# A change to a kernel

A Trainium2 kernel in raw Bass. Each change is traced through the code before it is run; then its result is given, and at the end why.

## The inputs

From the reference program:

~~~python
kernel_name = 'mk_seq_preln_d1_jaxref_r4_e22d92'
~~~

The reference program's inputs, by name, type and shape:

~~~text
L0_attn_x: float32 [4, 2048, 256]
L0_attn_mask: int32 [4, 512]
L0_attn_Wq: float32 [256, 256]
L0_attn_bq: float32 [256]
L0_attn_Wk: float32 [256, 256]
L0_attn_bk: float32 [256]
L0_attn_Wv: float32 [256, 256]
L0_attn_bv: float32 [256]
L0_attn_Wo: float32 [256, 256]
L0_attn_bo: float32 [256]
L0_ffn_router_w: float32 [8, 256]
L0_ffn_w1: float32 [8, 512, 256]
L0_ffn_b1: float32 [8, 512]
L0_ffn_w2: float32 [8, 256, 512]
L0_ffn_b2: float32 [8, 256]
~~~

## The kernel

This version passes the check below. Parts that the changes do not touch are left out, as marked.

~~~python
import math
from contextlib import ExitStack
import concourse.bass as bass
from concourse import mybir
F32, F16, BF16 = mybir.dt.float32, mybir.dt.float16, mybir.dt.bfloat16
I32, U32 = mybir.dt.int32, mybir.dt.uint32
ACT = mybir.ActivationFunctionType
ALU = mybir.AluOpType
AX = mybir.AxisListType
P = 128
B, S, D = 4, 2048, 256
H, HD = 16, 16
E, F = 8, 512
T = B * S
C = 128
STEPS = S // C
KC = D // P
VC = HD + 1
HC = H // KC
PAIRS = H // 2
STACK = 3 * 2 * HD
FC = F // P
MT = 256
CAP = T + MT
UNITS = (2 * T + E * (P - 1)) // P
# ... lines 26 to 32 stand in the diff
DUMMY_UNITS = 4 * MT
DUMMY = E * CAP
ROWS = DUMMY + E * MT
ROW = D + 4
TOKEN, PROB1, PROB2, FIRST = range(D, ROW)
WS = 16.0
QS = 0.5
EPS = 1e-5
DEN_EPS = 1e-6 * QS * QS
C_IDENT, C_IOTA8, C_CAPS, C_TRI8, C_TILES = 0, 128, 136, 144, 208
C_POW, C_LN, C_PAD = 280, 284, 285
PADS = 2 * (E + 1)
C_TOKEN, C_END = C_PAD + PADS, C_PAD + PADS + STEPS * B
BR = 32
H_TRI, H_ONES, H_END = 0, 128, 256
B_IDENT, B_MASK, B_BLOCK, B_END = 0, P, P + C, P + C + KC * HC * VC
def constants():
# ... lines 50 to 60 left out
    f[:, C_TOKEN:] = p[:, None] + (C * np.arange(STEPS)[:, None] + S * np.arange(B)).reshape(-1)
# ... lines 62 to 69 left out
def build(nc, x, wqkvo, bqk, bv, bo, rw, w1, b1, w2, b2, cf, ch, cb, out):
    qk_dram = nc.dram_tensor("qk_parts", (2, 2, 4, P, B * C), F16, kind="Internal").ap()
    xg_dram = nc.dram_tensor("expert_in", (ROWS, ROW), F32, kind="Internal").ap()
    x_steps = x.rearrange("(b i p) d -> i p b d", b=B, p=C)
    out_steps = out[0:T].rearrange("(b i p) d -> i p b d", b=B, p=C)
    with ExitStack() as ctx:
        def sem(name):
            return ctx.enter_context(nc.semaphore(name))
        def sb(name, shape, dt, where=ctx):
            return where.enter_context(nc.sbuf_tensor(name, shape, dt))
# ... lines 80 to 82 left out
        was = sb("was", [P, 2, 4, KC, D], F16)
# ... lines 84 to 86 left out
        b1s = sb("b1s", [P, E * FC], F32)
        table = sb("table", [1, 2, NS], I32)
        warm = sb("warm", [P, 1], F32)
        tile_expert = sb("tile_expert", [P, NS], F32)
        pads = sb("pads", [P, 2, ROW], F32)
        dummy_token = sb("dummy_token", [P, 2 * E], F32)
        att = ExitStack()
# ... lines 94 to 104 left out
        bvs = sb("bvs", [P, D], F32, att)
        boh = sb("boh", [2 * BR, D], F16, att)
        rws = sb("rws", [P, KC, E], F32, att)
        w1raw = sb("w1raw", [P, F], F32, att)
        xs = sb("xs", [P, B, D], F32, att)
        xr = sb("xr", [P, 2, B, D], F32, att)
# ... lines 111 to 119 left out
        xn = sb("xn", [P, B, D], F32, att)
# ... lines 121 to 123 left out
        kn = sb("kn", [P, B, D], F32, att)
        state = sb("state", [P, B, KC, HC * VC], F32, att)
        ut = sb("ut", [P, 2, KC * HC * VC], F32, att)
        rden = sb("rden", [P, 2, H], F32, att)
        at = sb("at", [P, D], F32, att)
        aT = sb("aT", [P, 2, KC, C], F16, att)
        x1 = sb("x1", [P, B, D], F32, att)
        xn2 = sb("xn2", [P, 2, B, ROW], F32, att)
        xn2T = sb("xn2T", [P, 2, KC, C], F32, att)
        lg = sb("lg", [P, B, E], F32, att)
        mx = sb("mx", [P, B, 8], F32, att)
        ix = sb("ix", [P, B, 8], U32, att)
        pd = sb("pd", [P, B], F32, att)
        one_exp = sb("one_exp", [P, B, 3], F32, att)
        oh = sb("oh", [P, B, 2, E], F32, att)
        cnt = sb("cnt", [P, B, E], F16, att)
        base = sb("base", [P, E], F32, att)
        sel = sb("sel", [P, B, 2, E], F32, att)
# ... lines 142 to 148 stand in the diff
        tiles_f, chain_f = rows8(chain_f[:, 0:7 * E]), chain_f[:, 7 * E:]
        tiles_i, chain_f = rows8(chain_f[:, 0:3 * E].bitcast(I32)), chain_f[:, 3 * E:]
        uptos, chain_f = rows8(chain_f[:, 0:3 * E]), chain_f[:, 3 * E:]
        past, chain_f = rows8(chain_f[:, 0:6 * E]), chain_f[:, 6 * E:]
        upto, chain_f = rows8(chain_f[:, 0:E * E]), chain_f[:, E * E:]
        upto_pair, chain_f = chain_f[:, 0:E + 1], chain_f[:, E + 1:]
        ninth, sums, first_i, to_turn = chain_f[:, 0:2], chain_f[:, 2:8], chain_f[:, 8:11].bitcast(I32), chain_f[:, 11:17]
        experts_wide = lt[:].rearrange("p a n -> p (a n)")[:, 0:2 * P].rearrange("p (a n) -> p a n", a=2)
        moe = ExitStack()
        w2s = sb("w2s", [P, 2, E, FC, D], F16, moe)
        w2raw = sb("w2raw", [P, E, FC, D], F32, moe)
        b2s = sb("b2s", [P, E, D], F32, moe)
        xg = sb("xg", [P, 2, 2, ROW], F32, moe)
        gT = sb("gT", [P, 2, 2, KC * MT], F16, moe)
        g = sb("g", [P, 2, FC, MT], F32, moe)
        ghl = sb("ghl", [P, 2, 2, FC, MT], F16, moe)
        yt = sb("yt", [P, 2, 2, D], F32, moe)
        either = sb("either", [P, 2, 2], F32, moe)
        row_prob = sb("row_prob", [P, NT, 2], F32, moe)
        row_token = sb("row_token", [P, NT, 2], I32, moe)
        to_token = sb("to_token", [P, 2, 2], I32, moe)
        settled = sb("settled", [1, 2, FULL], I32, moe)
# ... lines 171 to 184 left out
        route_bank = lambda c, b: [pR, pS[0], pS[1], pF[0]][b] if c == STEPS + 1 else pR
        route_copy = lambda c, b: xn[:, b] if c == STEPS + 1 else xn2T[:, b % 2].rearrange("p k n -> p (k n)")
# ... lines 187 to 207 left out
        xT_ps, xT_hi, xT_lo = sem("xT_ps"), sem("xT_hi"), sem("xT_lo")
        qk_ps, qk_neg, qk_lin, qk_f = sem("qk_ps"), sem("qk_neg"), sem("qk_lin"), sem("qk_f")
        qk_hi, qk_lo, q_out, k_out = sem("qk_hi"), sem("qk_lo"), sem("q_out"), sem("k_out")
        stack_in = [sem("stack_in0"), sem("stack_in1")]
        v_ps, v_done, v_hi, v_lo = sem("v_ps"), sem("v_done"), sem("v_hi"), sem("v_lo")
        kn_ps, kn_done = sem("kn_ps"), sem("kn_done")
        sc_ps, sc_hi, sc_lo = sem("sc_ps"), sem("sc_hi"), sem("sc_lo")
        o_ps, den_add, den_rec, at_done = sem("o_ps"), sem("den_add"), sem("den_rec"), sem("at_done")
        u_ps, ut_done, state_new = sem("u_ps"), sem("ut_done"), sem("state_new")
        aT_ps, aT_hi, aT_lo, wo_ps = sem("aT_ps"), sem("aT_hi"), sem("aT_lo"), sem("wo_ps")
        x1_done, x1_out = sem("x1_done"), sem("x1_out")
        xn2_done, xn2T_ps, xn2T_done, lg_ps = sem("xn2_done"), sem("xn2T_ps"), sem("xn2T_done"), sem("lg_ps")
        rt = sem("rt")
        top_exp = sem("top_exp")
        cnt_done, pos_ps = sem("cnt_done"), sem("pos_ps")
# ... lines 223 to 229 stand in the diff
            return 2 * j + c, j + c // 2
        END = STEPS + 3
        def iterations(engine, body):
            body(0, 0)
            body(0, 1, back=False)
            body(0, 1, front=False)
            for c in range(2, END):
                body(0, c)
        def real(j, c):
            return not isinstance(j, int) or 0 <= c < STEPS
        xg_in = [sem("xg_in0"), sem("xg_in1")]
        w2_in = [sem(f"w2_in{n}") for n in range(E // 2)]
        b2_in, w2_hi, w2_lo = sem("b2_in"), sem("w2_hi"), sem("w2_lo")
        gt_ps, gt_hi, gt_lo, h_ps = sem("gt_ps"), sem("gt_hi"), sem("gt_lo"), sem("h_ps")
        gelu, g_hi, g_lo, y_ps = sem("gelu"), sem("g_hi"), sem("g_lo"), sem("y_ps")
        which, meta, y_biased, y_done = sem("which"), sem("meta"), sem("y_biased"), sem("y_done")
# ... lines 246 to 248 left out
        W2Q = 4
        W2E = E // W2Q
# ... lines 251 to 253 left out
        def tiles(engine, body, first=-2):
            for c in range(first, LEAD):
                body(0, c)
            with engine.Fori(0, (FULL - PRE - 2) // 2) as j:
                for c in (LEAD, LEAD + 1):
# ... lines 259 to 263 left out
        def is_lead(j, c):
            return isinstance(j, int) and c < LEAD
        def is_split(j, c):
            return is_lead(j, c) and c >= PRE
        def halves(j, c):
            return 1 if is_split(j, c) and c == PRE else 2
        def slots(j, c):
            if is_split(j, c):
                p = c - PRE
# ... lines 273 to 276 left out
        def parts_of(j, c):
            if is_lead(j, c):
                return sum(parts(n) for n in range(c + 1))
            return 2 * j + c + 1 - LEAD + parts_of(0, LEAD - 1)
        def loaded(j, c):
            if is_lead(j, c):
                return 16 * sum(parts(n) for n in range(c % 2, c + 1, 2))
            return 16 * (j + (c - LEAD) // 2 + 1) + loaded(0, LEAD - 2 + c % 2)
# ... lines 285 to 290 left out
        def done_of(j, c):
            return 2 * (2 * j + c) + 2 - (not is_lead(j, c) or c >= PRE)
        def added_of(j, c):
            return ADDED0 + 32 * (j + c // 2 + 1) - 16 * (c % 2 == 0 and (not is_lead(j, c) or c >= PRE))
        def feature_rows(m, par):
            return qf[:, par, m] if m < 2 else kf[:, m - 2]
        def carry_wait(engine):
            engine.sem_inc(passed[engine.engine], 1)
        block = ctx.enter_context(nc.Block())
        @block.sync
        def _(sp):
# ... lines 302 to 305 left out
            sp.dma_start(bvs[:], bv.partition_broadcast(P)).then_inc(consts_in, 16)
            sp.dma_start(bos[:], bo.partition_broadcast(P)).then_inc(consts_in, 16)
# ... lines 308 to 310 left out
            def body(j, c, front=True, back=True):
# ... lines 312 to 315 left out
                if nx:
                    sp.wait_ge(xn_done, 4 * i + 4)
                    sp.dma_start(xs[:], x_steps[bass.ds(i + 1, 1)].rearrange("i p b d -> p (i b) d")).then_inc(x_in, 16)
                if ro:
                    sp.wait_ge(x1_done, 4 * r + 4)
                    sp.dma_start(out_steps[bass.ds(r, 1)].rearrange("i p b d -> p (i b) d"), x1[:]).then_inc(x1_out, 16)
                if fr:
                    par = c % 2
                    sp.dma_start(xr[:, par], x_steps[bass.ds(i, 1)].rearrange("i p b d -> p (i b) d")).then_inc(xr_in[par], 16)
# ... lines 325 to 334 left out
                    for t, sent in enumerate((q_out, k_out)):
# ... lines 336 to 338 left out
                        if t == 0 and c >= 2:
                            sp.wait_ge(sc_ps, 16 * (i - 1))
# ... lines 341 to 352 left out
                if c == 1 and front:
                    sp.wait_ge(w1_lo, 1)
                    sp.dma_start(w1raw[:], w1[:, F:2 * F]).then_inc(w1_in, 16)
                if fr and nx and c > 0:
                    sp.wait_ge(w1_lo, i + 1)
                    sp.dma_start(w1raw[:], w1[:, bass.ds(i * F + F, F)]).then_inc(w1_in, 16)
                if c == 2:
                    sp.wait_ge(pads_set, 4)
                    for n in range(E):
                        sp.dma_start(xg_dram[DUMMY + n * MT:DUMMY + (n + 1) * MT].rearrange("(s p) d -> p s d", p=P),
                                     pads[:]).then_inc(pads_out, 16)
                        sp.dma_start(out[T + (n + 1) * MT:T + (n + 2) * MT].rearrange("(s p) d -> p s d", p=P),
                                     pads[:, :, 0:D]).then_inc(spare_out, 16)
                if c == 3:
                    sp.wait_ge(pads_out, 16 * E)
# ... lines 368 to 394 stand in the diff
                if not is_tile(j, c):
                    return
# ... lines 397 to 408 stand in the diff
                for h, row in enumerate(rows):
                    part = xg[:, c % 2, h:h + 1] if is_split(j, c) else xg[:, c % 2]
                    sp.dma_start(part, xg_dram[bass.ds(row, size), :].rearrange("(s p) d -> p s d", p=P)).then_inc(xg_in[c % 2], 16)
            tiles(sp, load, 0)
        @block.tensor
        def _(pe):
            def split3(out, lhs, rhs, n, parts=((0, 0), (0, 1), (1, 0)), low_wait=None, go_on=False):
                terms = [(a, b_, k) for a, b_ in parts for k in range(n)]
                for t, (a, b_, k) in enumerate(terms):
                    if low_wait and t == 2 * n:
                        pe.wait_ge(*low_wait)
                    mm = nc.tensor.matmul(out, lhs(a, k), rhs(b_, k), start=(t == 0 and not go_on), stop=(t == len(terms) - 1))
                return mm
            def body(j, c, front=True, back=True):
                i, _ = front_of(j, c)
# ... lines 424 to 458 left out
                def values(n):
# ... lines 460 to 462 left out
                    for b in (2 * n, 2 * n + 1):
                        mm = split3(pF[n][:, (b % 2) * D:(b % 2 + 1) * D], lambda a, k: xT[:, a, k, b * C:(b + 1) * C],
                                    lambda a, k: was[:, a, 2, k], KC)
                    mm.then_inc(v_ps, 1)
                def k_rows(n):
# ... lines 468 to 473 left out
                    for b in (2 * n, 2 * n + 1):
                        for k in range(KC):
                            c0 = (b % 2) * D + k * P
                            mm = nc.tensor.transpose(pU[:, c0:c0 + P], kf[:, k, b * C:(b + 1) * C], ident)
                    mm.then_inc(kn_ps, 1)
                def scores(b, n):
# ... lines 480 to 482 left out
                    if not fr and b == 0 and n >= 2:
                        pe.wait_ge(v_done, min(2 * (c + 1), 2 * STEPS))
# ... lines 485 to 493 left out
                    mm.then_inc(sc_ps, 1)
                def attend(b):
# ... lines 496 to 512 left out
                    mm.then_inc(o_ps, 1)
# ... lines 514 to 519 left out
                    mm.then_inc(u_ps, 1)
# ... lines 521 to 526 left out
                def out_project(s, b):
# ... lines 528 to 533 left out
                    nc.tensor.matmul(pA[:, D:2 * D], chs[0:2 * BR, H_ONES:H_ONES + P], boh[:], start=True, stop=False)
                    split3(pA[:, D:2 * D], lambda a, k: aT[:, a, k], lambda a, k: was[:, a, 3, k], KC, go_on=True).then_inc(wo_ps, 1)
                def route_transpose(b):
                    g = 4 * r + b
                    pe.wait_ge(xn2_done, g + 1)
# ... lines 539 to 574 left out
                if c == STEPS + 1:
# ... lines 576 to 582 left out
                if sc and c != STEPS + 1:
                    route_positions()
                if c == STEPS + 1:
                    out_project(r, 3)
                    idle_products(12)
# ... lines 588 to 617 left out
                if ro and c != STEPS:
# ... lines 619 to 622 left out
                if ro and c != STEPS:
# ... lines 624 to 628 left out
                if c == STEPS:
# ... lines 630 to 660 left out
            def idle_products(n):
                for _ in range(n):
                    nc.tensor.matmul(pO[:], ident16, mask16, start=True, stop=True)
            pe.wait_ge(cb_in, 16)
            idle_products(16)
            pe.wait_ge(cf_in, 16)
            iterations(pe, body)
            def tile(j, c):
                t, th = front_of(j, c)
                def hidden_layer():
                    p1 = (c + 1) % 2
                    experts = [pe.value_load(table[0:1, 1, bass.ds(n, 1)], min_val=0, max_val=E - 1) for n in slots(j, c + 1)]
# ... lines 673 to 678 left out
                    for f in range(FC):
                        for h, e in enumerate(experts):
                            c0 = h * P
                            mm = split3(hidden[p1][f // 2][:, (f % 2) * MT + c0:(f % 2) * MT + c0 + width],
                                        lambda a, k: w1s[:, a, bass.ds(e * KC + k, 1), f * P:(f + 1) * P].rearrange("p e f -> p (e f)"),
# ... lines 684 to 695 left out
                def second_layer():
                    experts = [pe.value_load(table[0:1, 1, bass.ds(n, 1)], min_val=0, max_val=E - 1) for n in slots(j, c)]
                    pe.wait_ge(g_lo, t + 1)
                    if c == 0:
                        pe.wait_ge(w2_lo, W2Q)
                    if c >= 2:
                        pe.wait_ge(y_biased, biased_of(j, c - 2))
                    for s in range(halves(j, c)):
                        e = experts[s % len(experts)]
                        mm = split3(y_bank[c % 2][:, s * D:(s + 1) * D], lambda a, f: ghl[:, c % 2, a, f, s * P:(s + 1) * P],
                                    lambda a, f: w2s[:, a, bass.ds(e, 1), f].rearrange("p e d -> p (e d)"), FC)
                    mm.then_inc(y_ps, 1)
                if c == -1:
                    turn()
                    hidden_layer()
                    return
                if is_tile(j, c + 1):
                    hidden_layer()
                if is_tile(j, c + 2):
# ... lines 715 to 721 stand in the diff
            nc.tensor.transpose(pA[0:1, 256:256 + P], to_turn[:, 1:2], ident)
            nc.tensor.transpose(pA[0:1, 256 + SINGLES:256 + SINGLES + P], to_turn[:, 0:1], ident)
            for n in range(2):
                mm = nc.tensor.transpose(pU[0:1, n * P:(n + 1) * P], to_turn[:, 2 + n:3 + n], ident)
            mm.then_inc(tab_ps, 1)
            idle_products(8)
            pe.wait_ge(tab, TAB)
            tiles(pe, tile)
        @block.scalar
        def _(act):
            raw = kst[:].bitcast(F32).rearrange("p a b c -> p (a b c)")[:, 0:4 * KC * D]
            act.dma_start(cbs[:], cb).then_inc(cb_in, 16)
            act.dma_start(raw.rearrange("p (w n) -> p w n", w=4 * KC),
                          wqkvo.rearrange("w (k p) n -> p (w k) n", p=P)).then_inc(raw_in, 16)
            def normalise(i, half, first=False):
# ... lines 737 to 753 left out
            def body(j, c, front=True, back=True):
# ... lines 755 to 761 left out
                def kn_rows(n):
                    act.wait_ge(kn_ps, 2 * s + 1 + n)
                    if c >= 2:
                        act.wait_ge(u_ps, 4 * s)
                    nc.scalar.activation(kn[:, 2 * n:2 * n + 2].rearrange("p b d -> p (b d)"), pU[:], ACT.Copy).then_inc(kn_done, 1)
                def score_hi(b, n):
                    g = 16 * s + 4 * b + n
                    act.wait_ge(sc_ps, g + 1)
                    if n == 0 and not (c == 1 and b < 2):
                        act.wait_ge(o_ps, 4 * s + b - 1)
# ... lines 772 to 796 left out
                def v_high(i=i):
                    par = 0 if c == 1 and front else c % 2
                    act.wait_ge(v_done, 2 * i + 2)
                    if c >= 2:
                        act.wait_ge(o_ps, 4 * (i - 1))
                    nc.scalar.activation(vhl[:, par, 0].rearrange("p b n -> p (b n)"),
                                         v[:, par].rearrange("p b h c -> p (b h c)"), ACT.Copy).then_inc(v_hi, 1)
                def row_copy(b):
                    g = 4 * r + b
                    act.wait_ge(xn2T_ps, g + 1)
                    if c != STEPS + 1 and not (c == 2 and b < 2):
# ... lines 808 to 814 left out
                def w1_high(i=i):
                    act.wait_ge(w1_in, 16 * i + 16)
                    nc.scalar.activation(w1s[:, 0, bass.ds(i, 1)].rearrange("p i f -> p (i f)"), w1raw[:], ACT.Copy,
# ... lines 818 to 822 left out
                if c == STEPS + 1:
# ... lines 824 to 841 left out
                if sc and c != STEPS + 1:
                    top_probability()
                if c == STEPS + 1:
                    w2_high(0)
                    w2_high(1)
# ... lines 847 to 906 left out
                    score_hi(3, 1)
                left = c == 1 and not front
                if nx and c >= 2 or left:
                    normalise(i + 1, 0)
                if bk:
                    score_hi(3, 2)
                    score_hi(3, 3)
                    out_hi(s, 2)
                if nx and c != 1 or left:
                    normalise(i + 1, 1)
                if fr and c >= 2 or left:
                    v_high()
            def w2_high(n):
                act.wait_ge(w2_in[n], 16)
                nc.scalar.activation(w2s[:, 0, n * W2E:(n + 1) * W2E].rearrange("p e f d -> p (e f d)"),
# ... lines 922 to 936 stand in the diff
                t, _ = front_of(j, c)
                p1 = (c + 1) % 2
                def gelus():
                    experts = [act.value_load(table[0:1, 1, bass.ds(n, 1)], min_val=0, max_val=E - 1) for n in slots(j, c + 1)]
                    width = P if is_split(j, c + 1) else MT
                    if c + 1 >= 2:
                        act.wait_ge(g_lo, t)
                    for f in range(FC):
                        act.wait_ge(h_ps, 2 * t + 3 + f // 2)
                        for h, e in enumerate(experts):
                            c0 = (f % 2) * MT + h * P
                            nc.scalar.activation(g[:, p1, f, h * P:h * P + width], hidden[p1][f // 2][:, c0:c0 + width], ACT.Gelu,
                                                 bias=b1s[:, bass.ds(e * FC + f, 1)], scale=1.0 / WS).then_inc(gelu, 1)
                def rows_high():
                    act.wait_ge(gt_ps, t + 3)
# ... lines 952 to 971 left out
        def _(dve):
# ... lines 973 to 979 left out
            def norm_moments(i, st, mv, ve, sems):
# ... lines 981 to 985 left out
                V.tensor_reduce(ve[:], mv[:, :, 1:3], AX.X, ALU.add).then_inc(sems[2], 1)
# ... lines 987 to 993 left out
            def norm1_shift(i, first=False):
# ... lines 995 to 997 left out
                V.scalar_tensor_tensor(sh1[:], mv1[:, :, 0], -1.0, rs1[:], ALU.mult, ALU.mult).then_inc(ln1_sh, 1)
            def body(j, c, front=True, back=True):
# ... lines 1000 to 1014 left out
                def norm2_apply(b):
# ... lines 1016 to 1019 left out
                    V.scalar_tensor_tensor(xn2[:, rp, b, 0:D], x1[:, b], mv2[:, b, 0:1], rs2[:, b:b + 1].to_broadcast([P, D]),
                                           ALU.subtract, ALU.mult).then_inc(xn2_done, 1)
                def attention(b):
                    g = 4 * s + b
                    dve.wait_ge(o_ps, g + 1)
                    o = pO[:, 0:H * VC].rearrange("p (h c) -> p h c", c=VC)
                    V.tensor_scalar(rden[:, 0], o[:, :, HD], DEN_EPS, None, ALU.add).then_inc(den_add, 1)
# ... lines 1027 to 1031 left out
                    V.tensor_tensor(at[:].rearrange("p (h c) -> p h c", c=HD), o[:, :, 0:HD],
                                    rden[:, 1].unsqueeze(2).to_broadcast([P, H, HD]), ALU.mult).then_inc(at_done, 1)
                def state_part(b):
                    g = 4 * s + b
                    dve.wait_ge(u_ps, g + 1)
                    if not (c == 1 and b < 2):
                        dve.wait_ge(state_new, g - 1)
                    V.tensor_tensor(ut[:, b % 2], pU[:, 0:KC * HC * VC], block_mask, ALU.mult).then_inc(ut_done, 1)
# ... lines 1040 to 1044 left out
                def residual(s, b, buffer):
# ... lines 1046 to 1048 left out
                    if b == 0:
                        dve.wait_ge(xr_in[s_par], 16 * (s_half + 1))
                        if c >= 2:
                            dve.wait_ge(x1_out, 16 * s)
                            dve.wait_ge(xn2_done, 4 * s)
                    V.scalar_tensor_tensor(x1[:, b], pA[:, D:2 * D], 1.0 / WS, xr[:, buffer, b], ALU.mult, ALU.add).then_inc(x1_done, 1)
                    stats2(s, b)
                def values(n):
                    dve.wait_ge(v_ps, 2 * i + 1 + n)
                    if c >= 2 and n == 0:
                        dve.wait_ge(u_ps, 4 * (i - 1))
                    V.scalar_tensor_tensor(v[:, par, 2 * n:2 * n + 2, :, 0:HD],
                                           pF[n][:].rearrange("p (b h c) -> p b h c", b=2, h=H), 1.0 / WS,
                                           bvs[:].rearrange("p (h c) -> p h c", h=H).unsqueeze(1).to_broadcast([P, 2, H, HD]),
                                           ALU.mult, ALU.add).then_inc(v_done, 1)
# ... lines 1064 to 1068 left out
                def router():
# ... lines 1070 to 1080 left out
                    link(r, V.tensor_reduce(ixf, ix[:, :, 0:2].unsqueeze(3), AX.X, ALU.add))
# ... lines 1082 to 1084 left out
                    V.tensor_reduce(xn2[:, rp, :, FIRST], ixf[:, :, 0:1], AX.X, ALU.add).then_inc(rt, 1)
                    links[0] += 1
                    with nc.allow_low_precision("0 or 1"):
                        V.tensor_reduce(cnt[:], oh[:].rearrange("p b t e -> p b e t"), AX.X, ALU.add).then_inc(cnt_done, 1)
                def row_data():
                    links[0] = 6
                    V.tensor_reduce(xn2[:, qp, :, TOKEN], cfs[:, bass.ds(q * B + C_TOKEN, B)].unsqueeze(2), AX.X, ALU.add)
                    dve.wait_ge(top_exp, 4 * q + 4)
                    link(q, V.tensor_reduce(pd[:], one_exp[:, :, 0:2], AX.X, ALU.add))
                    link(q, V.reciprocal(one_exp[:, :, 2], pd[:]))
                    V.tensor_reduce(xn2[:, qp, :, PROB1], one_exp[:, :, 2:3], AX.X, ALU.add)
                    V.tensor_reduce(xn2[:, qp, :, PROB2], one_exp[:, :, 1:3], AX.X, ALU.mult)
                def router_slots():
# ... lines 1098 to 1100 left out
                    link(q, V.tensor_tensor(pos, pR[:, POS:POS + B * E].rearrange("p (b e) -> p b e", b=B),
                                            base[:].unsqueeze(1).to_broadcast([P, B, E]), ALU.add))
                    link(q, V.tensor_tensor(sel[:], oh[:], pos.unsqueeze(2).to_broadcast([P, B, 2, E]), ALU.mult))
                    if c >= 5:
                        dve.wait_ge(scat_out[qp], 128 * qh)
                    with nc.allow_low_precision("whole numbers below 2**24"):
                        V.tensor_reduce(cur[:, qp], sel[:].rearrange("p b t e -> p (b t) e"), AX.X, ALU.add).then_inc(slot_done, 1)
                    link(q, V.tensor_tensor(base[:], pR[:, COUNT:COUNT + E], base[:], ALU.add))
                    assert links[0] == RT, links
                def w1_low(i=i):
                    dve.wait_ge(w1_hi, i + 1)
                    V.scalar_tensor_tensor(w1s[:, 1, bass.ds(i, 1)].rearrange("p i f -> p (i f)"), w1raw[:], WS,
                                           w1s[:, 0, bass.ds(i, 1)].rearrange("p i f -> p (i f)"), ALU.mult, ALU.subtract).then_inc(w1_lo, 1)
                def feature(m):
# ... lines 1115 to 1118 left out
                    V.tensor_tensor(feature_rows(m, par), et[:, m % 2], lt[:, m % 2], ALU.add).then_inc(qk_f, 1)
# ... lines 1120 to 1125 left out
                if fr and c < 2:
                    if c == 0:
                        attention_weight(1)
                        dve.wait_ge(bo_hi, 1)
                        V.scalar_tensor_tensor(boh[BR:2 * BR], bos[BR:2 * BR], WS / BR, boh[BR:2 * BR], ALU.mult, ALU.subtract).then_inc(bo_lo, 1)
# ... lines 1131 to 1149 left out
                    if c == 0:
                        V.memset(pads[:].rearrange("p s d -> p (s d)"), 0.0).then_inc(pads_set, 1)
# ... lines 1152 to 1154 left out
                        for n in range(2):
                            V.tensor_copy(pads[:, n, TOKEN:TOKEN + 1], cfs[:, C_PAD + n:C_PAD + n + 1]).then_inc(pads_set, 1)
# ... lines 1157 to 1159 left out
                if c == STEPS + 1:
# ... lines 1161 to 1169 left out
                if sc and c not in (STEPS, STEPS + 1):
# ... lines 1171 to 1175 left out
                if ro and c != STEPS:
# ... lines 1177 to 1179 left out
                if c == STEPS + 1:
                    V.tensor_scalar(ready[:, 0:1], base[0:1, 0:1], float(PRE * MT), -128.0, ALU.is_ge, ALU.mult).then_inc(ready_set, 1)
                if sc and c not in (STEPS, STEPS + 1):
# ... lines 1183 to 1185 left out
                if c == STEPS:
# ... lines 1187 to 1190 left out
                if c == STEPS:
# ... lines 1192 to 1231 left out
                    norm_moments(i + 1, st1, mv1, ve1, (ln1_st, ln1_mv, ln1_ve))
                if fr:
                    values(0)
                if bk:
                    residual(s, 1, sp_)
                if nx or left:
                    norm1_shift(i + 1)
                if bk:
                    score_lo(3, 0)
                    score_lo(3, 1)
                    attention(2)
                    state_part(2)
                    score_lo(3, 2)
                    score_lo(3, 3)
                if fr:
# ... lines 1247 to 1252 stand in the diff
                    w1_low()
                if bk:
                    attention(3)
                    state_part(3)
            norm1_stats(0)
            norm_moments(0, st1, mv1, ve1, (ln1_st, ln1_mv, ln1_ve))
            norm1_shift(0, first=True)
            dve.wait_ge(cf_in, 16)
            dve.wait_ge(consts_in, CONSTS)
            V.tensor_copy(base[:], cfs[:, C_CAPS:C_CAPS + E]).then_inc(base_set, 1)
            V.tensor_scalar(negb[:], bqks[:], -1.0, None, ALU.mult).then_inc(bias_prep, 1)
            V.tensor_scalar(linb[:], bqks[:], QS, None, ALU.mult).then_inc(bias_prep, 1)
            raw = kst[:].bitcast(F32).rearrange("p a b c -> p (a b c)")[:, 0:4 * KC * D].rearrange("p (w k n) -> p w k n", w=4, k=KC)
            def attention_weight(w):
                dve.wait_ge(wsplit_hi, w + 1)
                V.scalar_tensor_tensor(was[:, 1, w], raw[:, w], WS, was[:, 0, w], ALU.mult, ALU.subtract).then_inc(wsplit_lo, 1)
            attention_weight(0)
            def w2_low(n):
                dve.wait_ge(w2_hi, n + 1)
                lot = lambda x: x.rearrange("p e f d -> p (e f d)")
                V.scalar_tensor_tensor(lot(w2s[:, 1, n * W2E:(n + 1) * W2E]), lot(w2raw[:, n * W2E:(n + 1) * W2E]), WS,
                                       lot(w2s[:, 0, n * W2E:(n + 1) * W2E]), ALU.mult, ALU.subtract).then_inc(w2_lo, 1)
            iterations(dve, body)
            done = [0]
            def count(ins):
                done[0] += 1
                ins.then_inc(tab, 1)
            def settle(later=0):
                dve.wait_ge(tab, done[0] - later)
# ... lines 1282 to 1288 stand in the diff
            count(V.tensor_scalar(tiles_i[:, 0], tiles_f[:, 0], float(P - 1), None, ALU.add))
            settle()
            count(V.tensor_scalar(tiles_i[:, 1], tiles_i[:, 0], int(math.log2(P)), None, ALU.logical_shift_right))
            count(V.tensor_scalar(tiles_i[:, 2], tiles_i[:, 0], int(math.log2(MT)), None, ALU.logical_shift_right))
            settle()
            count(V.tensor_copy(tiles_f[:, 1:3].rearrange("p a e -> p (a e)"), tiles_i[:, 1:3].rearrange("p a e -> p (a e)")))
            settle()
            tri = cfs[:, C_TRI8:C_TRI8 + E * E].rearrange("p (a b) -> p a b", a=E)
            count(V.tensor_tensor(upto, raw_pairs.unsqueeze(1).to_broadcast([P, E, E]), tri, ALU.mult))
            settle()
            count(V.tensor_reduce(upto_pair[:, 1:1 + E], upto, AX.X, ALU.add))
            settle()
            count(V.tensor_scalar(upto_pair[:, 1:1 + E], upto_pair[:, 1:1 + E], float(FULL), None, ALU.min))
            settle()
            count(V.tensor_tensor(pairs, upto_pair[:, 1:1 + E], upto_pair[:, 0:E], ALU.subtract))
            settle()
            count(V.scalar_tensor_tensor(lone, pairs, -2.0, units, ALU.mult, ALU.add))
            settle()
            count(V.tensor_reduce(ninth[:, 0:1], lone, AX.X, ALU.add))
            settle()
            count(V.tensor_scalar(ninth[:, 1:2], ninth[:, 0:1], float(SINGLES), None, ALU.is_gt))
            settle()
            count(V.tensor_tensor(lone[:, E - 1:E], lone[:, E - 1:E], ninth[:, 1:2], ALU.subtract))
            count(V.tensor_tensor(pairs[:, E - 1:E], pairs[:, E - 1:E], ninth[:, 1:2], ALU.add))
            count(V.tensor_tensor(upto_pair[:, E:E + 1], upto_pair[:, E:E + 1], ninth[:, 1:2], ALU.add))
            settle()
            count(V.tensor_tensor(upto, lone.unsqueeze(1).to_broadcast([P, E, E]), tri, ALU.mult))
            count(V.tensor_scalar(pair_row, pairs, -float(MT), float(CAP), ALU.mult, ALU.add))
            count(V.tensor_copy(uptos[:, 0:2], upto_pair[:, 1:1 + E].unsqueeze(1).to_broadcast([P, 2, E])))
            settle()
            count(V.tensor_reduce(uptos[:, 2], upto, AX.X, ALU.add))
            count(V.scalar_tensor_tensor(lone_row[:, 0:E - 1], pairs[:, 1:E], float(MT), pair_row[:, 0:E - 1], ALU.mult, ALU.add))
            count(V.tensor_scalar(lone_row[:, E - 1:E], pair_row[:, E - 1:E], float(DUMMY_UNITS), None, ALU.add))
            settle()
            number = cfs[:, C_TOKEN:C_TOKEN + 1]
            count(V.tensor_scalar(past[:, 0:3], uptos, number, None, ALU.is_le))
            count(V.scalar_tensor_tensor(lone_row, lone, -float(P), lone_row, ALU.mult, ALU.add))
            settle()
            count(V.tensor_tensor(past[:, 3:6], past[:, 0:3], tiles_f[:, 3:6], ALU.mult))
            settle()
            count(V.tensor_reduce(sums, past, AX.X, ALU.add))
            settle()
            count(V.scalar_tensor_tensor(to_turn[:, 4:5], sums[:, 0:1], float(E), sums[:, 4:5], ALU.is_lt, ALU.mult))
            count(V.scalar_tensor_tensor(to_turn[:, 1:2], pairs[:, 0:1], float(MT), sums[:, 5:6], ALU.mult, ALU.add))
            count(V.scalar_tensor_tensor(to_turn[:, 0:1], number, float(MT), sums[:, 3:4], ALU.mult, ALU.add))
            settle(2)
            count(V.tensor_scalar(first_i[:, 0:1], to_turn[:, 4:5], float(PRE), None, ALU.max))
            settle(2)
            count(V.scalar_tensor_tensor(to_turn[:, 1:2], number, float(P), to_turn[:, 1:2], ALU.mult, ALU.add))
            settle(1)
            count(V.tensor_scalar(first_i[:, 1:2], first_i[:, 0:1], 1, None, ALU.logical_shift_right))
# ... lines 1340 to 1348 stand in the diff
            count(V.tensor_copy(table[:, 0], pA[0:1, 256:256 + NS]))
            count(V.tensor_copy(table[:, 1], pA[0:1, 0:NS]))
# ... lines 1351 to 1357 stand in the diff
                    dve.wait_ge(gt_hi, t + 3)
                    n = halves(j, c + 2) * P
# ... lines 1360 to 1373 stand in the diff
                        dve.wait_ge(meta, t + 2)
                    ns = slots(j, c + 2)
                    for h, n in enumerate(ns):
                        mine = tile_expert[:, bass.ds(n, 1)]
                        rows = slice(h, h + 1) if is_split(j, c + 2) else slice(0, 2)
                        V.scalar_tensor_tensor(either[:, 0, rows], xg[:, c % 2, rows, FIRST], mine, xg[:, c % 2, rows, PROB1], ALU.is_equal,
                                               ALU.mult).then_inc(which, 1)
                        V.scalar_tensor_tensor(either[:, 1, rows], xg[:, c % 2, rows, FIRST], mine, xg[:, c % 2, rows, PROB2], ALU.not_equal,
                                               ALU.mult).then_inc(which, 1)
                    n = halves(j, c + 2)
                    V.tensor_copy(row_token[:, bass.ds(t + 2, 1), 0:n].rearrange("p t s -> p (t s)"), xg[:, c % 2, 0:n, TOKEN])
                    dve.wait_ge(which, which_of(j, c + 2))
                    V.tensor_tensor(row_prob[:, bass.ds(t + 2, 1), 0:n].rearrange("p t s -> p (t s)"), either[:, 0, 0:n], either[:, 1, 0:n],
                                    ALU.add).then_inc(meta, 1)
                if is_tile(j, c):
                    experts = [dve.value_load(table[0:1, 1, bass.ds(n, 1)], min_val=0, max_val=E - 1) for n in slots(j, c)]
                    dve.wait_ge(y_ps, t + 1)
                    if c == 0:
                        dve.wait_ge(b2_in, 16)
                    if c >= 2:
                        dve.wait_ge(added[c % 2], added_of(j, c - 2))
                    for h, e in enumerate(experts):
                        rows, n = (slice(h, h + 1), 1) if is_split(j, c) else (slice(0, 2), 2)
                        V.scalar_tensor_tensor(yt[:, c % 2, rows], y_bank[c % 2][:].rearrange("p (s d) -> p s d", s=2)[:, rows], 1.0 / WS,
                                               b2s[:, bass.ds(e, 1)].to_broadcast([P, n, D]), ALU.mult, ALU.add).then_inc(y_biased, 1)
                    dve.wait_ge(y_biased, biased_of(j, c))
                    for s in range(halves(j, c)):
                        weight = row_prob[:, bass.ds(t, 1), s:s + 1].rearrange("p t s -> p (t s)")
                        V.tensor_scalar(yt[:, c % 2, s], yt[:, c % 2, s], weight, None, ALU.mult).then_inc(y_done, 1)
            tiles(dve, tile)
        @block.gpsimd
        def _(pool):
# ... lines 1406 to 1409 left out
            def body(j, c, front=True, back=True):
# ... lines 1411 to 1417 left out
                def feature(m):
                    pool.wait_ge(qk_neg, 8 * i + 2 * m + 2)
                    pool.wait_ge(qk_lin, 4 * i + m + 1)
                    if c >= 2 and m == 0:
                        pool.wait_ge(o_ps, 4 * (i - 1))
                    if c >= 1 and m == 2:
                        pool.wait_ge(kn_ps, 2 * i)
                    G.tensor_tensor(feature_rows(m, par), et[:, m % 2], lt[:, m % 2], ALU.add).then_inc(qk_f, 1)
# ... lines 1426 to 1428 left out
                def state_add(b):
                    g = 4 * s + b
                    pool.wait_ge(ut_done, g + 1)
                    pool.wait_ge(o_ps, g + 1)
                    sb_ = state[:, b].rearrange("p k n -> p (k n)")
                    G.tensor_tensor(sb_, sb_, ut[:, b % 2], ALU.add).then_inc(state_new, 1)
                def scatter(b):
# ... lines 1436 to 1438 left out
                    for t in range(2):
                        G.indirect_dma_start(xg_dram, bass.IndirectOffsetOnAxis(ap=cur[:, qp, 2 * b + t:2 * b + t + 1], axis=0),
# ... lines 1441 to 1454 left out
                if c == STEPS + 1:
# ... lines 1456 to 1471 left out
                if sc and c != STEPS + 1:
# ... lines 1473 to 1487 left out
                if c == 2:
                    pool.wait_ge(pads_set, 4)
                    for n in range(2):
                        G.dma_start(out[T + n * P:T + (n + 1) * P], pads[:, n, 0:D]).then_inc(added[n], ADDED0)
# ... lines 1492 to 1499 left out
            def tile(j, c):
# ... lines 1501 to 1503 left out
                if not is_lead(j, c):
                    even, odd = [pool.value_load(settled[0:1, n, bass.ds(t - SPLIT, 1)], min_val=added_of(0, LEAD - 2 + n),
                                                 max_val=ADDED0 + 16 * (NT + 1)) for n in range(2)]
                if c == 0:
                    pool.wait_ge(x1_out, 16 * STEPS)
                    pool.wait_ge(pads_out, 16 * (E + 1))
                    pool.wait_ge(spare_out, 16 * E)
                elif c >= 2:
                    pool.wait_ge(added[c % 2], added_of(j, c - 2))
                pool.wait_ge(meta, t + 1)
                n = halves(j, c)
                G.tensor_copy(to_token[:, c % 2, 0:n], row_token[:, bass.ds(t, 1), 0:n].rearrange("p t s -> p (t s)")).then_inc(token_copy, 1)
# ... lines 1516 to 1518 left out
                elif c >= 1:
                    pool.wait_ge(added[(c - 1) % 2], added_of(j, c - 1))
# ... lines 1521 to 1523 left out
                for s in range(n):
                    if is_split(j, c) and s:
                        pool.wait_ge(added[c % 2], added_of(j, c) - 16)
                    G.indirect_dma_start(out, bass.IndirectOffsetOnAxis(ap=to_token[:, c % 2, s:s + 1], axis=0), yt[:, c % 2, s],
                                         None, compute_op=ALU.add).then_inc(added[c % 2], 16)
            pool.wait_ge(tab, TAB)
            tiles(pool, tile, 0)
            for n in range(2):
                pool.wait_ge(added[n], added_of(0, NT - 2 + n))
def kernel(**inputs):
# ... lines 1534 to 1538 left out
    data = {
        "x": a["x"].reshape(T, D),
        "wqkvo": np.stack([a["Wq"], a["Wk"], a["Wv"], a["Wo"]]),
        "bqk": np.concatenate([a["bq"], a["bk"]]).reshape(4, P).T,
        "bv": a["bv"].reshape(1, D),
        "bo": a["bo"].reshape(1, D),
        "rw": a["router_w"].T,
        "w1": a["w1"].reshape(E, F, KC, P).transpose(3, 0, 2, 1).reshape(P, E * KC * F),
        "b1": a["b1"].reshape(E * FC, P).T,
        "w2": a["w2"].reshape(E, D, FC, P).transpose(3, 0, 2, 1).reshape(P, E * FC * D),
        "b2": a["b2"].reshape(1, E * D),
# ... lines 1550 to 1558 left out
    args.append(nc.dram_tensor("out", (T + (E + 1) * MT, D), F32, kind="ExternalOutput").ap())
    build(nc, *args)
    got = run_bass_kernel_spmd(nc, [arrays], core_ids=[0])
    return got.results[0]["out"][0:T].reshape(B, S, D)
~~~

## The check

Each version is built for the chip and then run in the instruction-level simulator with its race detector on. The run must end, and the outputs must be finite and agree with the reference within bounds. A version can fail by a data race, a semaphore race, a deadlock, NaN or inf, wrong values, a read of memory that it has not written, or a refusal by the build. The simulator fills memory that was never written with NaN and refuses most reads of bytes that still belong to an earlier tile. The race detector takes semaphore waits and drains, with what follows from them, as order. Queue order serves between TensorE's matmuls and transposes, except in the row-tile case below; on another engine it does not order a compute instruction's write after an earlier compute instruction's read, whatever the distance. It also counts as data races, when nothing orders them, two engines on one PSUM bank and 32-partition quadrant, reads included; two matmuls from different row tiles of one tiling mode into one bank and quadrant; and two Pool instructions in which different Q7 cores both read or both write the same 16 partitions, the cores being counted from each operand's start partition. A wait on an engine's compute instruction covers its earlier compute instructions. Most reads of SBUF or PSUM bytes last written under another tensor's name are refused, padding included.

## Change 1, to the kernel above

~~~diff
--- before.py
+++ after.py
@@ -26,7 +26,7 @@
 FULL = 2 * T // MT
 SINGLES = UNITS - 2 * FULL
 SPLIT = (SINGLES + 1) // 2
-PRE = 2
+PRE = 4
 LEAD = PRE + SPLIT
 NT = SPLIT + FULL
 NS = SINGLES + FULL
@@ -142,7 +142,7 @@
         cur = sb("cur", [P, 2, 2 * B], I32, att)
         tails_i = sb("tails_i", [1, E], I32, att)
         ready = sb("ready", [1, 2], F32, att)
-        ready_i = sb("ready_i", [1, 1], I32, att)
+        ready_i = sb("ready_i", [1, 2], I32, att)
         att.close()
         rows8 = lambda x: x.rearrange("p (a e) -> p a e", e=E)
         chain_f = et[:].rearrange("p a n -> p (a n)")
@@ -223,7 +223,7 @@
         slot_done, base_set = sem("slot_done"), sem("base_set")
         scat_out = [sem("scat_out0"), sem("scat_out1")]
         tail_done, tail_out, tab = sem("tail_done"), sem("tail_out"), sem("tab")
-        tab_ps, ready_set = sem("tab_ps"), sem("ready_set")
+        tab_ps, ready_set, lists_ready = sem("tab_ps"), sem("ready_set"), sem("lists_ready")
         TAB_SUMS, TAB = 33, 37
         RT = 11
         def front_of(j, c):
@@ -368,27 +368,18 @@
                     with nc.allow_non_contiguous_dma("one number per row"):
                         sp.dma_start(xg_dram[DUMMY:ROWS, TOKEN:TOKEN + 1].rearrange("(s p) d -> p (s d)", p=P),
                                      dummy_token[:]).then_inc(pads_out, 16)
-                def w2_load(n):
-                    sp.dma_start(w2raw[:, n * W2E:(n + 1) * W2E].rearrange("p e f d -> p (e f d)"),
-                                 w2[:, n * W2E * FC * D:(n + 1) * W2E * FC * D]).then_inc(w2_in[n], 16)
                 if c == STEPS:
-                    sp.wait_ge(sc_ps, 16 * STEPS)
-                    w2_load(0)
-                    w2_load(1)
-                if c == STEPS + 1:
-                    sp.wait_ge(o_ps, 4 * STEPS)
-                    sp.wait_ge(xn2_done, 4 * STEPS)
-                    w2_load(2)
-                    w2_load(3)
+                    for n in range(W2Q):
+                        sp.wait_ge(*((sc_ps, 16 * STEPS) if n < W2Q // 2 else (o_ps, 4 * STEPS)))
+                        sp.dma_start(w2raw[:, n * W2E:(n + 1) * W2E].rearrange("p e f d -> p (e f d)"),
+                                     w2[:, n * W2E * FC * D:(n + 1) * W2E * FC * D]).then_inc(w2_in[n], 16)
+                    sp.wait_ge(u_ps, 4 * STEPS)
+                    sp.dma_start(b2s[:].rearrange("p e d -> p (e d)"), b2.partition_broadcast(P)).then_inc(b2_in, 16)
             iterations(sp, body)
-            sp.wait_ge(tail_done, 1)
-            for e in range(0, E, 2):
-                row = sp.value_load(tails_i[0:1, e:e + 1], min_val=0, max_val=ROWS - P)
-                sp.dma_start(xg_dram[bass.ds(row, P)], pads[:, 0]).then_inc(tail_out, 16)
-            sp.wait_ge(u_ps, 4 * STEPS)
-            sp.dma_start(b2s[:].rearrange("p e d -> p (e d)"), b2.partition_broadcast(P)).then_inc(b2_in, 16)
             sp.wait_ge(ready_set, 2)
+            sp.wait_ge(lists_ready, 1)
             odd_steps = sp.value_load(ready_i[0:1, 0:1], min_val=128 * (STEPS // 2 - 1), max_val=128 * STEPS // 2)
+            rows_ready = sp.value_load(ready_i[0:1, 1:2], min_val=1, max_val=2)
             sp.wait_ge(tab, TAB)
             def load(j, c):
                 t, th = front_of(j, c)
@@ -397,12 +388,13 @@
                 size = P if is_split(j, c) else MT
                 rows = [sp.value_load(table[0:1, 0, bass.ds(n, 1)], min_val=0, max_val=ROWS - size) for n in slots(j, c)]
                 if c == 0:
-                    sp.wait_ge(tail_out, 16 * E)
+                    sp.wait_ge(lists_ready, rows_ready)
                     sp.wait_ge(pads_out, 16 * (E + 1))
                     sp.wait_ge(scat_out[0], 128 * STEPS // 2)
                     sp.wait_ge(scat_out[1], odd_steps)
                 if c == PRE:
                     sp.wait_ge(scat_out[1], 128 * STEPS // 2)
+                    sp.wait_ge(tail_out, 16 * E)
                 if c >= 2:
                     sp.wait_ge(gt_ps, t - 1)
                     sp.wait_ge(meta, t - 1)
@@ -715,7 +707,7 @@
                     turn()
                 if is_tile(j, c):
                     second_layer()
-            idle_products(16)
+            idle_products(24)
             pe.wait_ge(tab, TAB_SUMS)
             nc.tensor.transpose(pA[:, 0:P], experts_wide[:, 1], ident)
             nc.tensor.transpose(pA[:, SINGLES:SINGLES + P], experts_wide[:, 0], ident)
@@ -922,15 +914,18 @@
                                      w2raw[:, n * W2E:(n + 1) * W2E].rearrange("p e f d -> p (e f d)"), ACT.Copy,
                                      scale=WS).then_inc(w2_hi, 1)
             iterations(act, body)
+            for n in range(2, W2Q):
+                w2_high(n)
             act.wait_ge(tail_done, 1)
-            for e in range(1, E, 2):
+            for e in range(E):
                 row = act.value_load(tails_i[0:1, e:e + 1], min_val=0, max_val=ROWS - MT)
                 if e < E - 1:
                     act.dma_start(xg_dram[bass.ds(row, P)], pads[:, 0]).then_inc(tail_out, 16)
                 else:
                     act.dma_start(xg_dram[bass.ds(row, MT)].rearrange("(s p) d -> p s d", p=P), pads[:]).then_inc(tail_out, 16)
-            for n in range(2, W2Q):
-                w2_high(n)
+            act.wait_ge(lists_ready, 1)
+            act.wait_ge(tail_out, 16 * E)
+            act.sem_inc(lists_ready, 1)
             act.wait_ge(ones_set, 1)
             nc.scalar.activation(warm[:], one_exp[:, 0, 0:1], ACT.Gelu)
             def tile(j, c):
@@ -1247,6 +1242,8 @@
                     values(1)
                 if bk:
                     out_lo(s, 2)
+                if c == STEPS + 1:
+                    w2_low(0)
                 if ro:
                     router()
                 if c == 1:
@@ -1282,7 +1279,8 @@
             V.tensor_copy(tails_i[:], base[0:1]).then_inc(tail_done, 1)
             V.memset(upto_pair[:, 0:1], 0.0)
             dve.wait_ge(ready_set, 1)
-            V.tensor_scalar(ready_i[:], ready[:, 0:1], float(128 * STEPS // 2), None, ALU.add).then_inc(ready_set, 1)
+            V.tensor_scalar(ready_i[:, 0:1], ready[:, 0:1], float(128 * STEPS // 2), None, ALU.add).then_inc(ready_set, 1)
+            V.tensor_scalar(ready_i[:, 1:2], ready[:, 0:1], 1.0 / 128.0, 2.0, ALU.mult, ALU.add).then_inc(lists_ready, 1)
             units, raw_pairs, pair_row, pairs, lone_row, lone = [tiles_f[:, n] for n in range(1, 7)]
             count(V.tensor_tensor(tiles_f[:, 0], base[:], cfs[:, C_CAPS:C_CAPS + E], ALU.subtract))
             settle()
@@ -1340,9 +1338,9 @@
             V.tensor_scalar(experts_wide, sums[:, 0:3:2].unsqueeze(2).to_broadcast([P, 2, P]), float(E - 1), None, ALU.min)
             settle()
             count(V.tensor_tensor(first_i[:, 2:3], first_i[:, 0:1], first_i[:, 1:2], ALU.subtract))
-            V.tensor_scalar(to_turn[:, 3:4], first_i[:, 1:2], 32.0, float(added_of(0, LEAD - 1) - 32), ALU.mult, ALU.add)
-            settle()
-            count(V.tensor_scalar(to_turn[:, 2:3], first_i[:, 2:3], 32.0, float(added_of(0, LEAD - 2) - 32), ALU.mult, ALU.add))
+            V.tensor_scalar(to_turn[:, 3:4], first_i[:, 1:2], 32.0, float(added_of(0, LEAD - 1) - 16 * PRE), ALU.mult, ALU.add)
+            settle()
+            count(V.tensor_scalar(to_turn[:, 2:3], first_i[:, 2:3], 32.0, float(added_of(0, LEAD - 2) - 16 * PRE), ALU.mult, ALU.add))
             assert done[0] == TAB_SUMS, done
             dve.wait_ge(tab_ps, 1)
             count(V.tensor_copy(tile_expert[:], pA[:, 0:NS]))
@@ -1351,7 +1349,7 @@
             count(V.tensor_copy(settled[:], pU[0:1, 0:2 * P].rearrange("p (a n) -> p a n", a=2)[:, :, 0:FULL]))
             settle()
             assert done[0] == TAB, done
-            w2_low(0)
+            w2_low(1)
             def tile(j, c):
                 t, th = front_of(j, c)
                 if is_tile(j, c + 2):
@@ -1360,14 +1358,12 @@
                     low_high = [x.rearrange("p (k n) -> p k n", k=KC)[:, :, 0:n] for x in (gT[:, c % 2, 1], rows_T[c % 2][:], gT[:, c % 2, 0])]
                     V.tensor_tensor(*low_high, ALU.subtract).then_inc(gt_lo, 1)
                 if c < 0:
-                    w2_low(c + 3)
+                    w2_low(c + 4)
                 if is_tile(j, c + 1):
                     p1 = (c + 1) % 2
                     n = halves(j, c + 1) * P
                     dve.wait_ge(g_hi, t + 2)
                     V.tensor_tensor(ghl[:, p1, 1, :, 0:n], g[:, p1, :, 0:n], ghl[:, p1, 0, :, 0:n], ALU.subtract).then_inc(g_lo, 1)
-                if c == -1:
-                    w2_low(3)
                 if is_tile(j, c + 2):
                     dve.wait_ge(xg_in[c % 2], loaded(j, c + 2))
                     if c + 2 >= 1:
~~~

### Trace

1. Hunks in order.
- `PRE` 2→4, which feeds `LEAD`, `halves`, `slots`, `done_of`, `added_of`, the tile loop and `ready`.
- `ready_i` becomes [1, 2]; a semaphore `lists_ready` is added.
- SP: four `w2raw` loads and the `b2s` load now sit in iteration `c == STEPS`; the `xn2_done` and `tail_done` waits and the even tail DMAs are gone; `rows_ready` is loaded; `tail_out` moves to `c == PRE`.
- PE: 24 idle products instead of 16.
- ACT: `w2_high(2)`, `w2_high(3)` come before the tails; it issues all eight tails, then `sem_inc(lists_ready, 1)`.
- DVE: `w2_low(0)` goes to `c == STEPS + 1`; a second `ready_i` column; new constants in `to_turn`; `w2_low` is renumbered.

2. Sizes. T = 8192, so `FULL` = 64, `UNITS` = 17400 // 128 = 135, `SINGLES` = 7, `SPLIT` = 4, `LEAD` = 8, `NT` = 68. The loop runs (64-4-2)//2 = 29 times over two tiles: 8 to 65. Two tiles, 66 and 67, remain for the part after it. Before, 30 trips from 6 also ended at 65. `LEAD` stays even, so slot parity holds. Lines 259 to 263 are left out. The count fits.

3. Does `added_of` still describe the half tile? Tile 4 alone has one half and is even. Even tiles 0, 2, 4, 6 add 32+32+16+32 = 112; `added_of(0, 6)` = ADDED0 + 128 - 16. Odd tiles add 128; `added_of(0, 7)` = ADDED0 + 128. `done_of(0, 4)` = 2*4 + 2 - 1 = 9, which is right.

4. Are the settled thresholds right? Let F be `first_i[:, 0]`, at least 4. Tiles before F + 4 hold floor(F/2)+2 odd and ceil(F/2)+2 even ones. Odd: 32*floor(F/2) + 128 - 64 = 32*(floor(F/2)+2). Even: 32*ceil(F/2) + 112 - 64 = 32*(ceil(F/2)+2) - 16. Both match. At F = 4 they are `ADDED0` + 128 and `ADDED0` + 112, equal to the `min_val` terms `added_of(0, LEAD - 2 + n)`. The old 32 was 16*PRE too.

5. Is an early load allowed before the last odd scatter and the tails? `ready` is -128 if `base[0:1, 0:1]` is at least `float(PRE * MT)` = 1024, else 0. With -128, expert 0 has at least four full pairs, and loads 0 to 3 read its rows 0 to 1023. Outstanding scatter rows start at its base, at 1024 or later; tails start at the final base. No bytes meet. With 0, `odd_steps` is 1024 and `rows_ready` is 2, so everything is waited for. At `c == PRE` both `scat_out[1]` and `tail_out` reach their full counts.

6. `ready_i[:, 1:2]` is -128/128 + 2 = 1 or 0 + 2 = 2, exact in fp32 and within `min_val=1, max_val=2`. DVE has waited `ready_set` ≥ 1 before reading `ready`. SP waits `ready_set` ≥ 2 and `lists_ready` ≥ 1 before the value loads, so both columns are written under that name. `ready_i` is the last tensor of `att`; a few bytes move no earlier one.

7. Can different increments meet a wait on `lists_ready`? ACT increments only after its own `act.wait_ge(lists_ready, 1)`, so the first increment is always DVE's. A wait for 2 needs both. ACT's increment follows `act.wait_ge(tail_out, 16 * E)`: eight DMAs of 16, 128, the full sum. The Trainium skill's DMA page warns that an intermediate value says nothing about which bytes have landed; only the full total is used here. No semaphore race.

8. Tails on ACT: `tails_i` and `pads` are written on DVE, and `tail_done` covers earlier DVE instructions. Bound `ROWS - MT` suits rows in an expert's region. No SP instruction now needs `tail_done`; its later tile loads wait `ready_set` 2 and `tab`, both later on DVE.

9. Does SP block itself at `c == STEPS`? It waits `sc_ps` 256, `o_ps` 64, `u_ps` 64. These need step 15's attention, run by PE in that iteration with s = 15. `residual` for step 15 needs `x1_out` 240, the store of r = 14; `if ro` stands earlier in that SP body, so it is already issued. The store of r = 15 belongs to `c == STEPS + 1`. No cycle shows.

10. Memory: `w2s` takes bytes 0 to 32767 of the shared space, `w2raw` the next 32768, `b2s` 8192 more. Does a tensor under `w2raw` quarters 2 and 3 live until `xn2_done`, such as `xr`? The `att` tensors ahead of `bvs` (lines 94 to 104) are left out, so offsets cannot be formed. `xn2_done` 64 follows from `o_ps` 64 through `at_done`, `wo_ps` and `x1_done`; a separate `o_ps` wait would be needless if `xn2_done` were the memory dependence. Likewise `u_ps` 64 already followed from `tail_done` through `state_part`. This suggests that the kept waits guard the bytes; it does not prove it.

11. `w2_high(2)` and `w2_high(3)` write bytes 8192 to 16383 and no longer wait `tail_done`; `w2_in` carries `o_ps` 64. `w2_low(0)` writes 16384 to 20479 before the table chain uses `et` and `lt`. If either lay there, the low weights would be overwritten. Their declarations are left out too, so this remains open and no printed line makes it a fault.

12. DVE's `w2_low(0)` waits `w2_hi` ≥ 1, with `router()` after it. Does ACT need step 15's router before `w2_high(0)`? `top_probability` belongs to the scatter step, one behind the router: at `c == STEPS + 1` it serves step 14. Lines 824 to 841 are unseen; printed lines form no cycle. The remaining calls run 1, then `c + 4` = 2 and 3. Each is made once, in `w2_hi` order, and PE needs `w2_lo` 4.

13. ACT's `w2_high(2)` waits `w2_in[2]`, sent by SP in iteration 16. ACT then waits `tail_done`, `lists_ready` and its own DMAs; DVE reaches those before it needs any ACT tile work. The eight extra idle products write `pO` with operands and bank already used by the first 16 on the same queue.

14. Weighing. Counts, thresholds, early reads and the new semaphore hold on paper. The riskiest access is the earlier overwrite of attention memory by `w2raw`, `b2s` and `w2s`; the printed closing lines are the `o_ps` and `u_ps` waits, resting on an unprinted layout. A data race there is the main alternative. The forecast is a pass.

Verdict before the run: it passes the check (chance of passing: 73 in 100).

### Result

The version passed the check. It also gave the right result on a Trainium2 chip.

## Why change 1 passed

A near version failed with a semaphore race:

~~~text
SemaphoreRace: SP (I-533) waits for semaphore $183 tail_out >= 16, which can be met by Activation (I-13391) (incremented it to 16) and also by Activation (I-13489) (incremented it to 128): on hardware the wait may pass after either.
~~~

From that version to this one (the hunks that bear on the fault; one other is left out):

~~~diff
--- before.py
+++ after.py
@@ -224,5 +224,5 @@
         scat_out = [sem("scat_out0"), sem("scat_out1")]
         tail_done, tail_out, tab = sem("tail_done"), sem("tail_out"), sem("tab")
-        tab_ps, ready_set = sem("tab_ps"), sem("ready_set")
+        tab_ps, ready_set, lists_ready = sem("tab_ps"), sem("ready_set"), sem("lists_ready")
         TAB_SUMS, TAB = 33, 37
         RT = 11
@@ -377,7 +377,8 @@
                     sp.dma_start(b2s[:].rearrange("p e d -> p (e d)"), b2.partition_broadcast(P)).then_inc(b2_in, 16)
             iterations(sp, body)
-            sp.wait_ge(ready_set, 3)
+            sp.wait_ge(ready_set, 2)
+            sp.wait_ge(lists_ready, 1)
             odd_steps = sp.value_load(ready_i[0:1, 0:1], min_val=128 * (STEPS // 2 - 1), max_val=128 * STEPS // 2)
-            tails_first = sp.value_load(ready_i[0:1, 1:2], min_val=16, max_val=16 * E)
+            rows_ready = sp.value_load(ready_i[0:1, 1:2], min_val=1, max_val=2)
             sp.wait_ge(tab, TAB)
             def load(j, c):
@@ -388,5 +389,5 @@
                 rows = [sp.value_load(table[0:1, 0, bass.ds(n, 1)], min_val=0, max_val=ROWS - size) for n in slots(j, c)]
                 if c == 0:
-                    sp.wait_ge(tail_out, tails_first)
+                    sp.wait_ge(lists_ready, rows_ready)
                     sp.wait_ge(pads_out, 16 * (E + 1))
                     sp.wait_ge(scat_out[0], 128 * STEPS // 2)
@@ -923,4 +924,7 @@
                 else:
                     act.dma_start(xg_dram[bass.ds(row, MT)].rearrange("(s p) d -> p s d", p=P), pads[:]).then_inc(tail_out, 16)
+            act.wait_ge(lists_ready, 1)
+            act.wait_ge(tail_out, 16 * E)
+            act.sem_inc(lists_ready, 1)
             act.wait_ge(ones_set, 1)
             nc.scalar.activation(warm[:], one_exp[:, 0, 0:1], ACT.Gelu)
@@ -1277,5 +1281,5 @@
             dve.wait_ge(ready_set, 1)
             V.tensor_scalar(ready_i[:, 0:1], ready[:, 0:1], float(128 * STEPS // 2), None, ALU.add).then_inc(ready_set, 1)
-            V.tensor_scalar(ready_i[:, 1:2], ready[:, 0:1], float(16 * (E - 1)) / 128.0, float(16 * E), ALU.mult, ALU.add).then_inc(ready_set, 1)
+            V.tensor_scalar(ready_i[:, 1:2], ready[:, 0:1], 1.0 / 128.0, 2.0, ALU.mult, ALU.add).then_inc(lists_ready, 1)
             units, raw_pairs, pair_row, pairs, lone_row, lone = [tiles_f[:, n] for n in range(1, 7)]
             count(V.tensor_tensor(tiles_f[:, 0], base[:], cfs[:, C_CAPS:C_CAPS + E], ALU.subtract))
~~~

The easiest place to break was the gate before tile 0. It must open early when expert 0 already holds 1024 rows, and otherwise only after all eight tail DMAs. Here SP waits `sp.wait_ge(lists_ready, rows_ready)`, with `rows_ready` 1 or 2. DVE makes the first increment. ACT makes the second only after `act.wait_ge(lists_ready, 1)` and `act.wait_ge(tail_out, 16 * E)`, so 1 always means DVE and 2 always means that all tails have landed.

The near version waited on `tail_out` itself with `tails_first`. For `ready` = -128 that is -128 * 112 / 128 + 128 = 16. Eight DMAs of 16 share that semaphore, with no order among them. The message reports just this: `tail_out >= 16` can be met by I-13391, which raised it to 16, or by I-13489, which raised it to 128.

The deciding rule is in the message: a wait must not be satisfiable by different increments, as it can be when an increment that it does not count is ordered neither after the wait nor after the increments that it counts. The DMA page agrees for DMAs in flight on one semaphore: only the full sum shows that data landed. The passing version waits on `tail_out` only for 128, on ACT and again on SP at `c == PRE`. The early start is safe because loads 0 to 3 read rows 0 to 1023, below any outstanding scatter or tail row.

The trace in hindsight. The forecast was right. Step 7 decided it: it ordered the two `lists_ready` increments and noted that only 128 on `tail_out` is used. Step 5 covered the early reads. The recounts hold: `UNITS` 135, `LEAD` 8, 29 trips over tiles 8 to 65, even sum 112, odd sum 128. Step 12's "at `c == STEPS + 1` it serves step 14" rests on left-out lines: the printed call is skipped there by `if sc and c != STEPS + 1`. Steps 9, 10 and 11 also rest on unprinted definitions and layout; step 10's inference from the kept waits is a guess. The pass settles the doubts in 10 and 11 for the checker, without showing the offsets. Step 14 ranked that overlay above the semaphore gate, where the near version failed.

To carry over. When a wait value is chosen at run time on a semaphore that several DMAs in flight raise, check each value below the full sum: if more than one completion can meet it, a separate semaphore whose increments are ordered among themselves removes the race, as it did here.
